# Multi-scale patch tokens, causal self-attention and tree feed-forward for sixteen images

A Trainium2 kernel in raw Bass, and a series of changes to it. Each change is traced through the code, then its result is given.

The kernel builds tokens for sixteen images from patches at three scales, runs twelve-head causal attention on each image, and ends with a 21-node output stage. Each engine has its own instruction stream, and counted semaphores order them; `Image.count` gives the count that an image and unit must reach. For attention, the PE writes nine units of scores per image into two alternating PSUM banks, the vector engine takes row maxima into `MX`, and these return as extra rows of `QS`. The scalar engine exponentiates a second, transposed set of scores from `T_BANK`, and the result is divided by row sums kept in column `HS` of `OB`. The token-building buffers live in `early`, which closes before `PT`, `X2` and the later buffers are allocated, so those share its space.

## The inputs

The reference program's inputs, by name, type and shape:

~~~text
x: float32 [16, 3, 64, 64]
L0_tok_W0: float32 [64, 48]
L0_tok_b0: float32 [64]
L0_tok_W1: float32 [64, 192]
L0_tok_b1: float32 [64]
L0_tok_W2: float32 [64, 768]
L0_tok_b2: float32 [64]
L0_tok_Wf: float32 [192, 192]
L0_tok_bf: float32 [192]
L0_tok_idx0: int32 [4096]
L0_tok_idx1: int32 [1024]
L0_tok_idx2: int32 [256]
L0_attn_W_attn: float32 [192, 576]
L0_attn_b_attn: float32 [576]
L0_attn_W_proj: float32 [192, 192]
L0_attn_b_proj: float32 [192]
L0_ffn_weights_in: float32 [21, 192]
L0_ffn_weights_out: float32 [21, 192]
~~~

## The kernel

This version passes the check below. Parts that the changes do not touch are left out, as marked.

~~~python
import concourse.bass as bass
from concourse import mybir
from contextlib import ExitStack
B, CH, IMG = 16, 3, 64
GP, EMB = 16, 64
D = 3 * EMB
S = IMG * IMG // GP
P = 128
TT = S // P
NT = B * TT
H, HS = 12, 16
HALF = D // 2
F0, F1, F2 = CH, 4 * CH, 16 * CH
T1, T2 = S // 4, S // 16
NODES = 21
NP = 32
QD = 4
BLOCKS = 2 * D // P
CHUNKS = (IMG // 2) ** 2 // P
OHRING = 3
NQ = NT // QD
XQ = 4
NH = NT // 2
KO = 6 * NODES
EPS = 1e-5
PARTS = 3
KQ = 6 * HS
KM = KQ + 2
G = 3
HG = H // G
SU = 9
VRING, RING = 4, 3
REST = D - P
SQ = 32
SCALE = 0.25
ROUNDS = (slice(2, 3), slice(0, 2))
TERMS = (((0, 1, 2), (3, 4), (5,)), ((0, 3, 5), (1, 4), (2,)))
def after(engine, semaphore, count):
    if count > 0:
        engine.wait_ge(semaphore, count)
class Image:
    def __init__(self, pair, off):
        self.pair, self.off = pair, off
        number = off if isinstance(pair, int) else None
        self.first, self.second, self.late, self.last = number == 0, number == 1, number == B - 2, number == B - 1
    def __add__(self, n):
        return Image(self.pair, self.off + n)
    def __sub__(self, n):
        return Image(self.pair, self.off - n)
    def count(self, per, more=0):
        return self.pair * (2 * per) + (self.off * per + more)
def vit_tower_kernel(nc, x0, x1, x2, ix0, ix2, w0, w1t, w2t, wft, bcol, bf,
                     wa, bqk, bvc, wp, bp, wint, wext, sel, identf, identb, maskq, interp, onesk, ix1r, iota,
                     out):
    fp32, bf16, i32 = mybir.dt.float32, mybir.dt.bfloat16, mybir.dt.int32
    ALU = mybir.AluOpType
    ACT = mybir.ActivationFunctionType
    AX = mybir.AxisListType
    ctx = ExitStack()
    with ctx:
        def sb(name, shape, dt=fp32):
            return ctx.enter_context(nc.sbuf_tensor(name, shape, dt))
        def sem(name):
            return ctx.enter_context(nc.semaphore(name))
        ID = sb("ID", [P, P])
        CARRY = sb("CARRY", [1, 2])
        WARM = sb("WARM", [1, 2])
        IDB = sb("IDB", [P, P], bf16)
        MASKQ = sb("MASKQ", [P, 4, P], bf16)
        W0S = sb("W0S", [EMB, GP * F0])
        W1S = sb("W1S", [HALF, 2, EMB])
        W2S = sb("W2S", [2 * F2, GP // 2, EMB])
        WFS = sb("WFS", [P, 3, D])
        WQ = sb("WQ", [P, 2, 2 * P])
        WV = sb("WV", [P, 2, P + D])
        WP = sb("WP", [P, 3, D])
        WIN = sb("WIN", [HALF, 2, NP])
        SEL = sb("SEL", [KO, PARTS])
        W6 = sb("W6", [KO, D], bf16)
        BC = sb("BC", [P, 3])
        BFB = sb("BFB", [P, D])
        BQK = sb("BQK", [P, BLOCKS])
        BVC = sb("BVC", [P, 2])
        BP = sb("BP", [P, D])
        BPV = sb("BPV", [P, D])
# ... lines 86 to 88 left out
        HT = sb("HT", [P, NT, D])
        ST = sb("ST", [P, NT, 6])
        MV = sb("MV", [P, NT, 2])
        VE = sb("VE", [P, NT])
        SD = sb("SD", [P, NT])
        RSTD = sb("RSTD", [P, NT])
        NMR = sb("NMR", [P, NT])
        XN = sb("XN", [P, TT, D])
        XNT = sb("XNT", [P, 2, S])
        PART = [sb(f"PART{i}", [P, BLOCKS, S], bf16) for i in range(2 * PARTS)]
        RES = sb("RES", [P, BLOCKS, S])
        QS = [sb(f"QS{i}", [KM, H, S], bf16) for i in range(RING)]
        KS = [sb(f"KS{i}", [KM, H, S], bf16) for i in range(RING)]
        VA = [sb(f"VA{i}", [P, TT, H, 32]) for i in range(VRING)]
        MX = sb("MX", [P, TT, H])
        MP = sb("MP", [P, G, TT, 2, HG], bf16)
        MT = sb("MT", [2 * HG, G, S], bf16)
        OB = sb("OB", [P, G, S // SQ, SQ])
        RC = sb("RC", [P, G, S // SQ])
        ON = sb("ON", [P, (S + P) // SQ, SQ])
        ONT = sb("ONT", [P, S + P])
        H2 = sb("H2", [P, TT, D])
        ST2 = sb("ST2", [P, TT, 6])
        with ExitStack() as early:
            tok = lambda name, shape, dt=fp32: early.enter_context(nc.sbuf_tensor(name, shape, dt))
# ... lines 114 to 118 left out
            X1 = tok("X1", [P, CHUNKS, F1 * B])
            IR = tok("IR", [P, GP * T1], i32)
            IOTA = tok("IOTA", [P, CHUNKS])
            OH = [tok(f"OH{i}", [P, GP * T1]) for i in range(OHRING)]
            E1 = tok("E1", [P, B * T1])
            E2 = tok("E2", [P, B * T2])
            Z2 = tok("Z2", [P, 2, D])
            LHB = tok("LHB", [P, TT, P])
            LH = tok("LH", [P, NT, P])
            RH = tok("RH", [P, B, D])
        WEX, WR = H2[0:KO, 0, :], H2[0:KO, 1, :]
        WPART = ON[0:KO, :, :].rearrange("p t d -> p (t d)").bitcast(bf16)[:, 0:PARTS * D].rearrange("p (n d) -> p n d", n=PARTS)
        PT = sb("PT", [P, SU, 512])
        X2 = sb("X2", [P, XQ * QD, D])
        X2T = [sb(f"X2T{i}", [HALF, 2, QD * P]) for i in range(2)]
        LGT = sb("LGT", [P, P])
        LG = sb("LG", [P, NT, NP])
        GE = sb("GE", [P, NT, NODES])
        SG = sb("SG", [P, NT, NODES])
        NS = sb("NS", [P, NT, NODES])
        RE = sb("RE", [P, NT, 22])
        QQ = sb("QQ", [P, NT, 10])
        QE = sb("QE", [P, NT, 12])
        CO = sb("CO", [P, NT, NODES])
        CR = sb("CR", [P, NT, NODES])
        C6 = sb("C6", [P, NT, KO], bf16)
        COT = [sb(f"COT{i}", [KO, QD * P], bf16) for i in range(2)]
        BANK = [ctx.enter_context(nc.psum_tensor(f"bank{i}", [P, 512], fp32)) for i in range(8)]
        ld_first = sem("ld_first")
        ht_ps, ht_ok = sem("ht_ps"), sem("ht_ok")
        ld_idx, ld_const, ld_interp, ld_z2 = sem("ld_idx"), sem("ld_const"), sem("ld_interp"), sem("ld_z2")
        g2_in = sem("g2_in")
        pt_ps, lh_ok, lhb_ok, rhc_ok = sem("pt_ps"), sem("lh_ok"), sem("lhb_ok"), sem("rhc_ok")
        ld_w6, ld_late, carry_init = sem("ld_w6"), sem("ld_late"), sem("carry_init")
        ld_row, oh_ok, oh_ps = sem("ld_row"), sem("oh_ok"), sem("oh_ps")
        x1_in = [sem(f"x1_in{i}") for i in range(CHUNKS)]
        g1a_ok, g1d_ok = sem("g1a_ok"), sem("g1d_ok")
        g0_in = [sem(f"g0_in{t}") for t in range(TT)]
        pe_a, pe_d = sem("pe_a"), sem("pe_d")
        act_a, dve_d = sem("act_a"), sem("dve_d")
# ... lines 159 to 163 left out
        third_ps, v_ps, v_ok = sem("third_ps"), sem("v_ps"), sem("v_ok")
        s_ps, max_ok, mh_ok, mp_ok, mt_ps, mt_ok = [
            sem(n) for n in ("s_ps", "max_ok", "mh_ok", "mp_ok", "mt_ps", "mt_ok")]
        st_ps, exp_ok, av_ps, ot_ok, cut_ok, carried = [sem(n) for n in ("st_ps", "exp_ok", "av_ps", "ot_ok", "cut_ok", "carried")]
        m_in = [sem(f"m_in{g}") for g in range(G)]
        rc_ok, on_ok, ont_ok, pj_ps, h2_ok = [
            sem(n) for n in ("rc_ok", "on_ok", "ont_ok", "pj_ps", "h2_ok")]
        w6_ok, x2p_ok, lgt_ok, lt_ps, ch_ok, cr_ok, cm_ok, c6_ok = [
            sem(n) for n in ("w6_ok", "x2p_ok", "lgt_ok", "lt_ps", "ch_ok", "cr_ok", "cm_ok", "c6_ok")]
        st2_ok, mv2_ok = sem("st2_ok"), sem("mv2_ok")
        ld_ones = sem("ld_ones")
        bpv_ps, bpv_ok, hb_ok = sem("bpv_ps"), sem("bpv_ok"), sem("hb_ok")
        x2_ok, x2t_ps, x2t_ok, lg_ps, lg_ok, ge_ok, tree = [
            sem(n) for n in ("x2_ok", "x2t_ps", "x2t_ok", "lg_ps", "lg_ok", "ge_ok", "tree")]
        co_ok, cot_ps, cot_ok, o_ps, o_ok = [
            sem(n) for n in ("co_ok", "cot_ps", "cot_ok", "o_ps", "o_ok")]
        out_ok = sem("out_ok")
        N_FIRST, N_CONST, N_LATE = 9, 5, 6
        S_BANK = [0, 1]
        T_BANK = [2, 3]
        O_BANK = [4, 5]
        MA, MB = 6, 7
        M_BANK = [MA, MA, O_BANK[1]]
        W_BANK = [O_BANK[0], O_BANK[0], MB]
        OUT_BANK = [2, 3, 6, 7]
        L_BANK = [O_BANK[0], MB]
        PAIRS = B // 2
        ORDER = ((0, 0), (0, 1), (0, 2), (0, 3), (1, 0), (0, 4), (0, 5), (0, 6), (0, 7)) + tuple((1, q) for q in range(1, PAIRS))
        HEADS, SECOND, OTHERS = slice(0, 2 * TT), slice(2 * TT, 4 * TT), slice(4 * TT, NT)
        def parts(b):
            return PART[PARTS * (b.off % 2):PARTS * (b.off % 2 + 1)]
        def pair(k):
            return 2 * ((k + 1) % 2) if k else 0
        block = ctx.enter_context(nc.Block())
        @block.sync
        def _(sp):
            for t, src in ((I2, ix2), (I0, ix0)):
                sp.dma_start(t[:, :], src).then_inc(ld_idx, 16)
            sp.dma_start(IR[:, :], ix1r.rearrange("(a n) -> a n", a=1).broadcast_to([P, GP * T1])).then_inc(ld_row, 16)
            sp.dma_start(IOTA[:, :], iota).then_inc(ld_row, 16)
            for s in range(CHUNKS):
                sp.dma_start(X1[:, s, :], x1[s * P:(s + 1) * P, :]).then_inc(x1_in[s], 16)
            sp.dma_start(LHB[:, :, :].rearrange("k t n -> k (t n)"), interp).then_inc(ld_interp, 16)
            sp.wait_ge(g2_in, 32)
            sp.dma_start(WEX, wext).then_inc(ld_w6, 16)
            sp.dma_start(SEL[:, :], sel).then_inc(ld_w6, 16)
            sp.dma_start(BQK[:, :], bqk).then_inc(ld_const, 16)
            sp.dma_start(WQ[:, 0, :], wa[0:P, 0:2 * P]).then_inc(ld_const, 16)
            sp.dma_start(WQ[REST:P, 1, :], wa[P:D, 0:2 * P]).then_inc(ld_const, 16)
            sp.dma_start(WV[:, 0, :], wa[REST:D, 2 * P:]).then_inc(ld_const, 16)
            sp.dma_start(WV[0:REST, 1, :], wa[0:REST, 2 * P:]).then_inc(ld_const, 16)
            sp.wait_ge(act_a, 6)
            for b in range(B):
                r = (b % 8) * T2
                sp.dma_start(RH[GP * F0:GP * F0 + T2, b, :], Z2[r:r + T2, b // 8, :]).then_inc(ld_z2, 16)
            sp.dma_start(BVC[:, :], bvc).then_inc(ld_late, 16)
            sp.dma_start(BP[:, :], bp.rearrange("(a n) -> a n", a=1).broadcast_to([P, D])).then_inc(ld_late, 16)
            sp.dma_start(WP[:, :, :], wp.rearrange("(k p) n -> p k n", k=3)).then_inc(ld_late, 16)
            sp.dma_start(IDB[:, :], identb).then_inc(ld_late, 16)
            sp.dma_start(MASKQ[:, :, :], maskq.rearrange("q (a k) -> q a k", a=1).broadcast_to([P, 4, P])).then_inc(ld_late, 16)
            sp.dma_start(WIN[:, :, :], wint.rearrange("(k p) n -> p k n", k=2)).then_inc(ld_late, 16)
            for i in range(RING):
                sp.dma_start(KS[i][KQ:KM, :, :].rearrange("r h s -> r (h s)"), onesk).then_inc(ld_ones, 16)
            def stack(f, w, n):
                sp.wait_ge((p0_ok, p1_ok, p2_ok)[n], f.count(2, 2))
                dst = (QS, KS)[w][f.off % RING]
                for k in TERMS[w][n]:
                    sp.dma_start(dst[HS * k:HS * (k + 1), :, :].rearrange("r h s -> r (h s)"),
                                 parts(f)[n][EMB * w:EMB * (w + 1), :, :].rearrange("p m s -> p (m s)")).then_inc(stacked[w][f.off % 2], 16)
            def maxima(b, g):
                sp.wait_ge(mt_ok, b.count(G, g + 1))
                sp.dma_start(QS[b.off % RING][KQ:KM, HG * g:HG * (g + 1), :], MT[:, g, :]).then_inc(m_in[g], 16)
            first = Image(0, 0)
            stack(first, 0, 0)
            for part in range(1, PARTS):
                for w in range(2):
                    stack(first, w, part)
# ... lines 241 to 262 left out
        def _(pool):
# ... lines 264 to 269 left out
            for t in range(TT):
                for g in range(GP):
                    j = t * GP + g
                    pool.indirect_dma_start(G0[:, t, F0 * g:F0 * (g + 1), :].rearrange("p f b -> p (f b)"), None, x0, bass.IndirectOffsetOnAxis(ap=I0[:, j:j + 1], axis=0)).then_inc(g0_in[t], 16)
            def low(b, w):
                pool.wait_ge(p1_ok, b.count(2, w + 1))
                pool.tensor_tensor(parts(b)[2][:, ROUNDS[w], :], RES[:, ROUNDS[w], :], parts(b)[1][:, ROUNDS[w], :], ALU.subtract).then_inc(p2_ok, 1)
            def biased(b):
                pool.wait_ge(xn_ok, b.count(1, 1))
                if b.first:
                    pool.wait_ge(bpv_ok, 1)
                hv = HT[:, TT * b.off:TT * (b.off + 1), :]
                pool.tensor_tensor(hv, hv, BPV[:, :].rearrange("p (a d) -> p a d", a=1).broadcast_to([P, TT, D]), ALU.add).then_inc(hb_ok, 1)
            def causal(b, g, own):
                n = 2 * g + own
                if not (b.first and n == 0):
                    pool.wait_ge(carried, b.count(6, n))
                pool.wait_ge(exp_ok, b.count(SU, 3 * g + 2 + own))
                pool.tensor_tensor(CARRY[:, 1:2], CARRY[:, 0:1], CARRY[:, 0:1], ALU.add).then_inc(carried, 1)
                for r in ([0, 1], [2])[own]:
                    n = 2 if r < 2 else 4
# ... lines 291 to 293 left out
            def normalise(b):
# ... lines 295 to 301 left out
                pool.tensor_tensor(rest, OB[:, 2, :, 0:HS].rearrange("p (t b) d -> p t b d", t=TT),
                                   RC[:, 2, :].rearrange("p (t b a) -> p t b a", t=TT, a=1).broadcast_to([P, TT, P // SQ, HS]), ALU.mult).then_inc(on_ok, 1)
            def step(b):
                f = b + 2
# ... lines 306 to 326 left out
            for k in range(2, NQ):
                if k == 4:
                    normalise(Image(0, B - 1))
                pool.wait_ge(nmr_ok, 4 if k < NQ - 1 else 5)
                if k >= XQ:
                    pool.wait_ge(x2t_ps, k - XQ + 1)
# ... lines 333 to 340 left out
        def _(act):
            act.dma_start(ID[:, :], identf).then_inc(ld_first, 16)
            for h in range(2):
                act.dma_start(W2S[h * F2:(h + 1) * F2, :, :],
# ... lines 345 to 348 left out
            act.dma_start(BC[:, :], bcol).then_inc(ld_first, 16)
            act.dma_start(BFB[:, :], bf.rearrange("(a n) -> a n", a=1).broadcast_to([P, D])).then_inc(ld_first, 16)
            act.dma_start(W1S[:, :, :], w1t.rearrange("(g f) e -> f g e", g=2)).then_inc(ld_first, 16)
            act.wait_ge(carry_init, 2)
            nc.scalar.activation(WARM[:, 0:1], WARM[:, 1:2], ACT.Sqrt)
            lh = LH[:, :, :].rearrange("k (b t) n -> k b t n", t=TT)
            def filters(t):
                nc.scalar.copy(lh[:, :, t, :], LHB[:, t, :].rearrange("k (a n) -> k a n", a=1).broadcast_to([P, B, P])).then_inc(lhb_ok, 1)
            act.wait_ge(ld_interp, 16)
            filters(0)
            filters(1)
            act.wait_ge(ld_first, 16 * N_FIRST)
            for q in range(4):
                act.wait_ge(pe_a, q + 1)
# ... lines 363 to 368 left out
            act.wait_ge(dve_d, 2)
            nc.scalar.copy(RH[0:GP * F0, :, :], C0[:, :].rearrange("p (a d) -> p a d", a=1).broadcast_to([GP * F0, B, D])).then_inc(rhc_ok, 1)
            def patches_t(t, q):
                act.wait_ge(pt_ps, 4 * t + q + 1)
                nc.scalar.copy(lh[0:GP * F0, 4 * q:4 * q + 4, t, :],
                               BANK[q % 2][0:GP * F0, :].rearrange("k (b n) -> k b n", b=4)).then_inc(lh_ok, 1)
            patches_t(0, 0)
            patches_t(0, 1)
            for j in (1, 3):
                act.wait_ge(oh_ps, CHUNKS)
                nc.scalar.copy(G1[:, 2 * F1 * j:2 * F1 * (j + 1), :].rearrange("p f b -> p (f b)"), BANK[4 + j][:, 0:2 * F1 * B]).then_inc(g1a_ok, 1)
            for n, q in enumerate((1, 3)):
# ... lines 381 to 386 left out
            def tokens(t, q):
                n = ORDER.index((t, q))
                act.wait_ge(ht_ps, n + 1)
                nc.scalar.copy(HT[:, :, :].rearrange("p (b t) d -> p b t d", t=TT)[:, 2 * q:2 * q + 2, t, :],
                               BANK[2 + n % 2][:, 0:2 * D].rearrange("p (b d) -> p b d", b=2)).then_inc(ht_ok, 1)
            def deviations(round_, tiles):
                act.wait_ge(var_ok, round_)
                nc.scalar.activation(SD[:, tiles], VE[:, tiles], ACT.Sqrt).then_inc(sd_ok, 1)
            def front(b):
                act.wait_ge(xt_ps, b.count(1, 1))
                nc.scalar.copy(XNT[:, :, :], BANK[O_BANK[1]][:, :].rearrange("p (k s) -> p k s", k=2)).then_inc(xnt_ok, 1)
            def norm(b):
                act.wait_ge(nmr_ok, 2 if b.off < 4 else 3)
                act.wait_ge(xt_ps, b.count(1))
                for t in range(TT):
                    k = TT * b.off + t
                    ins = nc.scalar.activation(XN[:, t, :], HT[:, k, :], ACT.Identity, bias=NMR[:, k:k + 1], scale=RSTD[:, k:k + 1])
                ins.then_inc(xn_ok, 1)
            def values(b):
                act.wait_ge(v_ps, b.count(1, 1))
                if b.first:
                    act.wait_ge(va_init, 2 * VRING)
                if b.off >= VRING:
                    act.wait_ge(av_ps, (b - VRING + 1).count(3))
                nc.scalar.copy(VA[b.off % VRING][:, :, :, 0:HS], BANK[MA][:, 0:2 * D].rearrange("p (t h d) -> p t h d", t=TT, h=H)).then_inc(v_ok, 1)
# ... lines 412 to 420 left out
            def middle(b, w):
                act.wait_ge(r_ok, b.count(2, w + 1))
                nc.scalar.copy(parts(b)[1][:, ROUNDS[w], :], RES[:, ROUNDS[w], :]).then_inc(p1_ok, 1)
            def exp(b, par, v):
                act.wait_ge(st_ps, b.count(SU, v + 1))
                if not b.first and v % 3 == 0:
                    act.wait_ge(av_ps, (b - 1).count(3, v // 3 + 1))
                nc.scalar.activation(PT[:, v, :], BANK[T_BANK[(SU * par + v) % 2]][:, :], ACT.Exp, scale=SCALE).then_inc(exp_ok, 1)
            def maxima(b, g):
                act.wait_ge(mt_ps, b.count(G, g + 1))
                nc.scalar.copy(MT[:, g, :], BANK[M_BANK[g]][0:2 * HG, 0:S // 2].bitcast(bf16)).then_inc(mt_ok, 1)
            def step(b, par):
                f = b + 2
# ... lines 434 to 497 left out
            front(first)
            act.wait_ge(ld_const, 16 * N_CONST)
            first_part(first, 0)
            first_part(first, 1)
# ... lines 502 to 526 left out
            def tokens_t(k):
                act.wait_ge(x2t_ps, k + 1)
                if k >= 2:
                    act.wait_ge(lg_ps, k - 1)
                for c in range(2):
                    nc.scalar.copy(X2T[k % 2][:, c, :], BANK[pair(k) + c][0:HALF, :]).then_inc(x2t_ok, 1)
            def logits_t(k):
                act.wait_ge(lg_ps, k + 1)
                if k >= 1:
                    act.wait_ge(lt_ps, k)
                nc.scalar.copy(LGT[:, :], BANK[O_BANK[1]][:, 0:P]).then_inc(lgt_ok, 1)
            def gelu(u):
                act.wait_ge(lg_ok, u + 1)
                rows = slice(u * NH, (u + 1) * NH)
                nc.scalar.activation(GE[:, rows, :], LG[:, rows, 0:NODES], ACT.Gelu).then_inc(ge_ok, 1)
            def coefficient_parts(u):
                rows = slice(u * NH, (u + 1) * NH)
                act.wait_ge(co_ok, u + 1)
                nc.scalar.copy(C6[:, rows, 0:3 * NODES].rearrange("p t (a n) -> p t a n", a=3),
                               CO[:, rows, :].rearrange("p t (a n) -> p t a n", a=1).broadcast_to([P, NH, 3, NODES])).then_inc(ch_ok, 1)
                act.wait_ge(cr_ok, u + 1)
                nc.scalar.copy(C6[:, rows, 3 * NODES:5 * NODES].rearrange("p t (a n) -> p t a n", a=2),
                               CR[:, rows, :].rearrange("p t (a n) -> p t a n", a=1).broadcast_to([P, NH, 2, NODES])).then_inc(cm_ok, 1)
            def coefficients_t(k):
                act.wait_ge(cot_ps, k + 1)
                if k >= 2:
                    act.wait_ge(o_ps, 2 * (k - 1))
                nc.scalar.copy(COT[k % 2][:, :], BANK[k % 2][0:KO, 0:QD * P // 2].bitcast(bf16)).then_inc(cot_ok, 1)
# ... lines 555 to 582 left out
        def _(dve):
# ... lines 584 to 587 left out
            for s in range(CHUNKS):
                after(dve, oh_ps, s - OHRING + 1)
                nc.vector.tensor_scalar(OH[s % OHRING][:, :], IR[:, :], IOTA[:, s:s + 1], None, ALU.is_equal).then_inc(oh_ok, 1)
            dve.wait_ge(ld_first, 16 * N_FIRST)
            dve.wait_ge(pe_d, 1)
            nc.vector.tensor_tensor(BFB[:, :], BANK[2][:, 0:D], BFB[:, :], ALU.add).then_inc(dve_d, 1)
            dve.wait_ge(pe_d, 2)
            nc.vector.tensor_copy(C0[:, :], BANK[3][0:GP * F0, 0:D]).then_inc(dve_d, 1)
# ... lines 596 to 605 left out
            for n in range(1, PARTS):
                dve.wait_ge(w6_ok, 4 + n)
                nc.vector.scalar_tensor_tensor(W6[:, :], WPART[:, n, :], SEL[:, n:n + 1], W6[:, :], ALU.mult, ALU.add).then_inc(w6_ok, 1)
            dve.wait_ge(oh_ps, CHUNKS)
            for j in (0, 2):
                nc.vector.tensor_copy(G1[:, 2 * F1 * j:2 * F1 * (j + 1), :].rearrange("p f b -> p (f b)"), BANK[4 + j][:, 0:2 * F1 * B]).then_inc(g1d_ok, 1)
# ... lines 612 to 615 left out
            def sums(q):
                dve.wait_ge(pe_d, 5 + q)
                nc.vector.tensor_tensor(RH[T1:P, 2 * q:2 * q + 2, :], BANK[4 + q % 4][T1:P, 0:2 * D].rearrange("p (b d) -> p b d", b=2),
                                        BFB[T1:P, :].rearrange("p (a d) -> p a d", a=1).broadcast_to([T1, 2, D]), ALU.add).then_inc(dve_d, 1)
            done = [0]
            def statistics(t, q):
                dve.wait_ge(ht_ok, ORDER.index((t, q)) + 1)
                for b in (2 * q, 2 * q + 1):
                    nc.vector.bn_stats(ST[:, TT * b + t, :], HT[:, TT * b + t, :]).then_inc(stat, 1)
                    done[0] += 1
            def variances(tiles):
                nc.vector.tensor_scalar(VE[:, tiles], MV[:, tiles, 1], EPS, None, ALU.add).then_inc(var_ok, 1)
            def aggregate(tiles):
                dve.wait_ge(stat, done[0])
                for k in range(tiles.start, tiles.stop):
                    nc.vector.bn_aggr(MV[:, k, :], ST[:, k, :]).then_inc(stat, 1)
                    done[0] += 1
                dve.wait_ge(stat, done[0])
                variances(tiles)
            def rstd(round_, tiles):
                dve.wait_ge(sd_ok, round_)
                nc.vector.reciprocal(RSTD[:, tiles], SD[:, tiles]).then_inc(rstd_ok, 1)
                dve.wait_ge(rstd_ok, round_)
                nc.vector.scalar_tensor_tensor(NMR[:, tiles], MV[:, tiles, 0], -1.0, RSTD[:, tiles], ALU.mult, ALU.mult).then_inc(nmr_ok, 1)
            def norm(b):
                dve.wait_ge(nmr_ok, 1 if b.off < 2 else 2)
                if not b.first:
                    dve.wait_ge(xt_ps, b.count(1))
                for t in range(TT):
                    k = TT * b.off + t
                    ins = nc.vector.tensor_scalar(XN[:, t, :], HT[:, k, :], RSTD[:, k:k + 1], NMR[:, k:k + 1], ALU.mult, ALU.add)
                ins.then_inc(xn_ok, 1)
            def row_max(b, par, u):
                dve.wait_ge(s_ps, b.count(SU, u + 1))
                if u % 3 == 0 and not b.first:
                    dve.wait_ge(mp_ok, (b - 1).count(G, u // 3 + 1))
                bank = BANK[S_BANK[(SU * par + u) % 2]]
                g, r = u // 3, u % 3
                if r == 0:
                    nc.vector.reduce_max(MX[:, 0, HG * g:HG * (g + 1)], bank[:, :].rearrange("p (h k) -> p h k", h=4), AX.X).then_inc(max_ok, 1)
                else:
                    nc.vector.reduce_max(MX[:, 1, HG * g + 2 * r - 2:HG * g + 2 * r], bank[:, :].rearrange("p (h k) -> p h k", h=2), AX.X).then_inc(max_ok, 1)
            def rest(b, w):
                dve.wait_ge(p0_ok, b.count(2, w + 1))
                if b.second:
                    dve.wait_ge(p2_ok, 2)
                elif not b.first:
                    dve.wait_ge(p2_ok, (b - 1).count(2, w + 1))
                bank, blocks = (BANK[MB], (0, 1)) if w else (BANK[O_BANK[1]], (2,))
                for n, m in enumerate(blocks):
                    ins = nc.vector.scalar_tensor_tensor(RES[:, m, :], bank[:, n * S:(n + 1) * S], BQK[:, m:m + 1], parts(b)[0][:, m, :],
                                                         ALU.add, ALU.subtract)
                ins.then_inc(r_ok, 1)
            def heads_by_token(b, late):
                dve.wait_ge(av_ps, b.count(3, 3 if late else 2))
                if not b.first:
                    dve.wait_ge(on_ok, (b - 1).count(2, 2))
                if late:
                    src, dst = BANK[MB][:, 0:S], OB[:, 2, :, :]
                    nc.vector.transpose(dst.rearrange("p b r -> p (b r)"), src).then_inc(ot_ok, 1)
                else:
                    src, dst = BANK[O_BANK[0]][:, :], OB[:, 0:2, :, :]
                    nc.vector.transpose(dst.rearrange("p g b r -> p (g b r)"), src).then_inc(ot_ok, 1)
            def over_sums(b):
                dve.wait_ge(ot_ok, b.count(2, 2))
                nc.vector.reciprocal(RC[:, :, :], OB[:, :, :, HS]).then_inc(rc_ok, 1)
            def heads_by_row(b):
                dve.wait_ge(on_ok, b.count(2, 2))
                if not b.first:
                    dve.wait_ge(pj_ps, (b - 1).count(1, 1))
                nc.vector.transpose(ONT[:, :], ON[:, :, :].rearrange("p b r -> p (b r)")).then_inc(ont_ok, 1)
            def minus_max(b, g):
                dve.wait_ge(max_ok, b.count(SU, 3 * g + 3))
                if not b.first:
                    dve.wait_ge(mt_ps, (b - 1).count(G, g + 1))
# ... lines 691 to 694 left out
            def residual(b):
                dve.wait_ge(pj_ps, b.count(1, 1))
                dve.wait_ge(hb_ok, b.count(1, 1))
                hv = HT[:, TT * b.off:TT * (b.off + 1), :]
                nc.vector.tensor_tensor(hv, BANK[MA][:, 0:2 * D].rearrange("p (t d) -> p t d", t=2), hv, ALU.add).then_inc(h2_ok, 1)
            def residual_statistics(b):
                dve.wait_ge(h2_ok, b.count(1, 1))
                for t in range(TT):
                    nc.vector.bn_stats(ST2[:, t, :], HT[:, TT * b.off + t, :]).then_inc(st2_ok, 1)
                dve.wait_ge(st2_ok, b.count(2, 2))
                for t in range(TT):
                    nc.vector.bn_aggr(MV[:, TT * b.off + t, :], ST2[:, t, :]).then_inc(mv2_ok, 1)
# ... lines 707 to 756 left out
            def first_low():
                dve.wait_ge(p1_ok, 2)
                dve.wait_ge(p2_ok, 1)
                nc.vector.tensor_tensor(PART[2][:, ROUNDS[1], :], RES[:, ROUNDS[1], :], PART[1][:, ROUNDS[1], :], ALU.subtract).then_inc(p2_ok, 1)
# ... lines 761 to 777 left out
            dve.wait_ge(bpv_ps, 1)
            nc.vector.tensor_tensor(BPV[:, :], BANK[O_BANK[0]][:, 0:D], BP[:, :], ALU.add).then_inc(bpv_ok, 1)
            statistics(0, 4)
            statistics(0, 5)
# ... lines 782 to 803 left out
            def norm2(k):
                dve.wait_ge(nmr_ok, 4 if k < NQ - 1 else 5)
                if k >= XQ:
                    dve.wait_ge(x2t_ps, k - XQ + 1)
                for j in range(QD * k, QD * k + (2 if k >= 2 else 4)):
                    ins = nc.vector.tensor_scalar(X2[:, j % (XQ * QD), :], HT[:, j, :], RSTD[:, j:j + 1], NMR[:, j:j + 1], ALU.mult, ALU.add)
                ins.then_inc(x2_ok, 1)
            links = [0]
            def link(ins):
                links[0] += 1
                ins.then_inc(tree, 1)
                dve.wait_ge(tree, links[0])
            def copy_logits(u):
                rows = slice(u * NH, (u + 1) * NH)
                dve.wait_ge(lt_ps, (u + 1) * NQ // 2)
                nc.vector.tensor_copy(LG[:, rows, :], BANK[L_BANK[u]][:, :].rearrange("p (t n) -> p t n", t=NH)).then_inc(lg_ok, 1)
# ... lines 820 to 846 left out
            def output(k):
                for j in range(2 * k, 2 * k + 2):
                    dve.wait_ge(o_ps, j + 1)
                    h = HT[:, 2 * j:2 * j + 2, :].rearrange("p t d -> p (t d)")
                    nc.vector.tensor_tensor(h, BANK[OUT_BANK[j % 4]][:, 0:2 * D], h, ALU.add).then_inc(o_ok, 1)
            norm2(0)
            norm2(1)
# ... lines 854 to 884 left out
        def _(pe):
            def pick(s):
                pe.wait_ge(x1_in[s], 16)
                pe.wait_ge(oh_ok, s + 1)
                for j in range(GP // 2):
                    ins = nc.tensor.matmul(BANK[4 + j // 2][:, (j % 2) * F1 * B:(j % 2 + 1) * F1 * B], OH[s % OHRING][:, j * P:(j + 1) * P], X1[:, s, :],
                                           start=s == 0 and j % 2 == 0, stop=s == CHUNKS - 1, skip_group_check=True)
                ins.then_inc(oh_ps, 1)
            def second_t(q):
                for j in range(4):
                    ins = nc.tensor.transpose(BANK[q][0:2 * F2, j * P:(j + 1) * P], G2[:, :, 4 * q + j], ID[:, :])
                ins.then_inc(pe_a, 1)
            def first_t(q):
                for j in range(4):
                    ins = nc.tensor.transpose(BANK[(2, 3, 0, 1)[q]][0:HALF, j * P:(j + 1) * P], G1[:, :, 4 * q + j], ID[:, :])
                ins.then_inc((pe_d, pe_a)[q % 2], 1)
            def patches_t(t, q):
                if q == 0:
                    pe.wait_ge(g0_in[t], 16 * GP)
                if t == 0 and q < 2:
                    pe.wait_ge(act_a, 5 + q)
# ... lines 906 to 925 left out
            pick(1)
            pe.wait_ge(ld_first, 16 * N_FIRST)
            pe.wait_ge(g2_in, 32)
            for q in range(4):
# ... lines 930 to 942 left out
            ins.then_inc(pe_a, 1)
            nc.tensor.matmul(BANK[2][:, 0:D], BC[0:EMB, 0:1].broadcast_to([EMB, P]), WFS[0:EMB, 0, :], start=True, stop=True).then_inc(pe_d, 1)
            nc.tensor.matmul(BANK[3][0:GP * F0, 0:D], W0S[:, :], WFS[0:EMB, 0, :], start=True, stop=True).then_inc(pe_d, 1)
            pick(5)
# ... lines 947 to 1011 left out
            def third_wide(b):
                if b.off >= 3:
                    pe.wait_ge(mt_ok, (b - 2).count(G))
                nc.tensor.matmul(BANK[O_BANK[1]][:, 0:S], WV[:, 0, 0:P], XNT[:, 1, :], start=True, stop=False, skip_group_check=True)
            def narrow(b):
# ... lines 1017 to 1023 left out
                nc.tensor.matmul(BANK[O_BANK[1]][:, 0:S], WV[0:REST, 1, 0:P], XNT[0:REST, 0, :],
                                 start=False, stop=True, skip_group_check=True).then_inc(third_ps, 1)
            def project(b):
                pe.wait_ge(ont_ok, b.count(1, 1))
                if b.off + 2 < B:
                    pe.wait_ge(mt_ok, (b + 2).count(G, 2))
                else:
                    pe.wait_ge(h2_ok, b.off)
                for t in range(TT):
                    nc.tensor.matmul(BANK[MA][:, t * D:(t + 1) * D], ONT[:, t * P:(t + 1) * P], WP[:, 0, :], start=t == 0, stop=False, skip_group_check=True)
                for t in range(TT):
                    ins = nc.tensor.matmul(BANK[MA][:, t * D:(t + 1) * D], ONT[:, S:S + P], WP[:, 1 + t, :], start=False, stop=True, skip_group_check=True)
                ins.then_inc(pj_ps, 1)
            def scores(b, par, u):
                n = SU * par + u
                if b.first:
                    if u >= 2:
                        pe.wait_ge(max_ok, u - 1)
                else:
                    pe.wait_ge(max_ok, b.count(SU, u - 1))
                bank = BANK[S_BANK[n % 2]]
                g, r = u // 3, u % 3
                if r == 0:
                    for j in range(HG):
                        h = HG * g + j
                        nc.tensor.matmul(bank[:, j * P:(j + 1) * P], QS[b.off % RING][0:KQ, h, 0:P], KS[b.off % RING][0:KQ, h, 0:P], start=j == 0, stop=False)
                    nc.tensor.matmul(bank[:, :], IDB[:, :], MASKQ[:, :, :].rearrange("p a k -> p (a k)"), start=False, stop=True).then_inc(s_ps, 1)
                else:
                    for j in range(2):
                        h = HG * g + 2 * (r - 1) + j
                        nc.tensor.matmul(bank[:, j * S:(j + 1) * S], QS[b.off % RING][0:KQ, h, P:S], KS[b.off % RING][0:KQ, h, :], start=j == 0, stop=False)
                    nc.tensor.matmul(bank[:, :].rearrange("p (h k) -> p h k", h=2)[:, :, P:S], IDB[:, :], MASKQ[:, 0:2, :],
                                     start=False, stop=True).then_inc(s_ps, 1)
            def max_t(b, g):
                pe.wait_ge(mp_ok, b.count(G, g + 1))
                if g == 0:
                    if b.off + 2 < B:
                        pe.wait_ge(v_ok, 2 if b.first else b.off + 3)
                    else:
                        pe.wait_ge(h2_ok, b.off - 2)
                elif g == 1:
                    if b.first:
                        pe.wait_ge(v_ok, 3)
                    else:
                        pe.wait_ge(mt_ok, b.count(G, 1))
                elif b.off + 3 < B:
                    pe.wait_ge(xnt_ok, b.off + 4)
                elif b.off + 2 < B:
                    pe.wait_ge(r_ok, (b + 2).count(2, 1))
                else:
                    pe.wait_ge(mt_ok, b.count(G))
                for t in range(TT):
                    ins = nc.tensor.transpose(BANK[M_BANK[g]][0:2 * HG, t * P // 2:(t + 1) * P // 2].bitcast(bf16),
                                              MP[:, g, t, :, :].rearrange("p a h -> p (a h)"), IDB[:, :])
                ins.then_inc(mt_ps, 1)
# ... lines 1079 to 1157 left out
            def first_step():
# ... lines 1159 to 1190 left out
                scores_t(first, 0, 5)
            def heads(b):
                queries_wide(b)
                third_wide(b)
                values_wide(b)
                narrow(b)
# ... lines 1197 to 1217 left out
            xn_t(first)
            pe.wait_ge(ld_late, 16 * N_LATE)
            nc.tensor.matmul(BANK[O_BANK[0]][:, 0:D], BVC[:, 0:1].broadcast_to([P, P]), WP[:, 0, :], start=True, stop=False)
            nc.tensor.matmul(BANK[O_BANK[0]][:, 0:D], BVC[:, 1:2].broadcast_to([P, P]), WP[:, 1, :], start=False, stop=True).then_inc(bpv_ps, 1)
            pe.wait_ge(ld_const, 16 * N_CONST)
            heads(first)
            tokens(0, 7)
# ... lines 1225 to 1230 left out
            heads(second)
            pe.wait_ge(ld_ones, 16 * RING)
            pe.wait_ge(lh_ok, 8)
            first_step()
# ... lines 1235 to 1237 left out
            def tokens_t(k):
# ... lines 1239 to 1241 left out
                if k == 0:
                    pe.wait_ge(max_ok, SU * B)
                elif k == 2:
                    pe.wait_ge(exp_ok, SU * B)
# ... lines 1246 to 1263 left out
            def logits_back(k):
                pe.wait_ge(lgt_ok, k + 1)
                u = k // (NQ // 2)
                if k % (NQ // 2) == 0:
                    pe.wait_ge(ot_ok, 2 * B - 1 + u)
                c = k % (NQ // 2) * P
                nc.tensor.transpose(BANK[L_BANK[u]][:, c:c + P], LGT[:, :], ID[:, :]).then_inc(lt_ps, 1)
# ... lines 1271 to 1322 left out
def _interp(length):
    import numpy as np
    pos = np.clip((np.arange(S, dtype=np.float32) + np.float32(0.5)) * np.float32(length / S) - np.float32(0.5), 0, length - 1)
    lo = np.floor(pos).astype(np.int32)
    hi = np.minimum(lo + 1, length - 1)
    w = (pos - lo).astype(np.float32)
    m = np.zeros((length, S), np.float32)
    np.add.at(m, (lo, np.arange(S)), np.float32(1) - w)
    np.add.at(m, (hi, np.arange(S)), w)
    return m
def kernel(x, L0_tok_W0, L0_tok_b0, L0_tok_W1, L0_tok_b1, L0_tok_W2, L0_tok_b2, L0_tok_Wf, L0_tok_bf,
# ... lines 1334 to 1339 left out
    def patches(p):
        h = IMG // p
        t = x.reshape(B, CH, h, p, h, p).transpose(2, 4, 3, 5, 1, 0)
        return t.reshape(h * h, B * p * p * CH)
    def by_width(a):
        n = a.ndim - 1
        by = a.reshape(a.shape[:-1] + (2, H // BLOCKS, BLOCKS, HS))
        return by.transpose(*range(n), n + 2, n, n + 3, n + 1).reshape(a.shape)
    def by_lane(a, n):
        h = a.reshape((G, HG, HS) + a.shape[1:])
        rows = np.zeros((HG, 2, HS) + a.shape[1:], np.float32)
        if n == 0:
            rows[:, 0], rows[:, 1] = h[0], h[1]
        else:
            rows[:, n - 1] = h[2]
        return rows.reshape((P,) + a.shape[1:])
# ... lines 1356 to 1359 left out
    bf16 = mybir.dt.np(mybir.dt.bfloat16)
    tri = np.tril(np.ones((P, P), bool))
    masked = np.float32(-2.0 ** 126)
    arrays = {
        "x0": patches(1), "x1": patches(2), "x2": patches(4),
        "ix0": i0.reshape(TT, P, GP).transpose(1, 0, 2).reshape(P, TT * GP),
        "ix2": i2.reshape(T2, 2, GP // 2).transpose(2, 0, 1).reshape(P, 2),
        "w0": np.asarray(L0_tok_W0), "w1t": np.asarray(L0_tok_W1).T, "w2t": np.asarray(L0_tok_W2).T,
        "wft": np.asarray(L0_tok_Wf).T, "bcol": np.concatenate([np.stack([np.asarray(v) for v in (L0_tok_b0, L0_tok_b1, L0_tok_b2)], 1), np.zeros((P - EMB, 3), np.float32)]),
        "bf": np.asarray(L0_tok_bf),
        "wa": np.concatenate([by_width(w_attn[:, :2 * D]), w_attn[:, 2 * D:]], 1), "bqk": by_width(b_attn[:2 * D]).reshape(BLOCKS, P).T,
        "bvc": np.stack([by_lane(b_attn[2 * D:], 0), by_lane(b_attn[2 * D:], 1)], 1),
        "wp": np.concatenate([by_lane(np.asarray(L0_attn_W_proj), n) for n in range(3)]), "bp": np.asarray(L0_attn_b_proj),
        "wint": np.concatenate([win, np.zeros((NP - NODES, D), np.float32)]).T,
        "wext": np.concatenate([wout] * 6),
        "sel": np.repeat(np.eye(PARTS, dtype=np.float32)[[0, 1, 2, 0, 1, 0]], NODES, 0),
        "identf": np.eye(P, dtype=np.float32), "identb": np.eye(P, dtype=np.float32).astype(bf16),
        "maskq": np.where(tri, np.float32(0), masked).astype(bf16),
        "interp": np.concatenate([np.zeros((GP * F0, S), np.float32), _interp(T2), _interp(T1)]),
        "onesk": np.ones((2, H * S), np.float32).astype(bf16),
        "ix1r": i1.reshape(T1, 2, GP // 2).transpose(2, 1, 0).reshape(GP * T1),
        "iota": np.arange(CHUNKS * P, dtype=np.float32).reshape(CHUNKS, P).T,
    }
    arrays = {n: np.ascontiguousarray(a) for n, a in arrays.items()}
    nc = bacc.Bacc("TRN2", target_bir_lowering=False, num_devices=1)
    args = [nc.dram_tensor(n, a.shape, mybir.dt.from_np(a.dtype), kind="ExternalInput").ap() for n, a in arrays.items()]
    out = nc.dram_tensor("out", (B * S, D), mybir.dt.float32, kind="ExternalOutput").ap()
    vit_tower_kernel(nc, *args, out)
    r = run_bass_kernel_spmd(nc, [arrays], core_ids=[0])
    return r.results[0]["out"].reshape(B, S, D)
~~~

## The check

Each version is built for the chip and then run in the instruction-level simulator with its race detector on. The run must end, and the outputs must be finite and agree with the reference within bounds. A version can fail by a data race (a PSUM bank conflict among them), a semaphore race, a deadlock, NaN or inf, wrong values, a read of memory that it has not written, or a refusal by the build. The simulator fills memory that was never written with NaN and refuses most reads of bytes that still belong to an earlier tile.

## Change 1, to the kernel above

~~~diff
--- before.py
+++ after.py
@@ -1046,7 +1046,10 @@
                 if r == 0:
                     for j in range(HG):
                         h = HG * g + j
-                        nc.tensor.matmul(bank[:, j * P:(j + 1) * P], QS[b.off % RING][0:KQ, h, 0:P], KS[b.off % RING][0:KQ, h, 0:P], start=j == 0, stop=False)
+                        ins = nc.tensor.matmul(bank[:, j * P:(j + 1) * P], QS[b.off % RING][0:KQ, h, 0:P], KS[b.off % RING][0:KQ, h, 0:P], start=j == 0, stop=g == 0 and j == HG - 1)
+                    if g == 0:
+                        ins.then_inc(s_ps, 1)
+                        return
                     nc.tensor.matmul(bank[:, :], IDB[:, :], MASKQ[:, :, :].rearrange("p a k -> p (a k)"), start=False, stop=True).then_inc(s_ps, 1)
                 else:
                     for j in range(2):
~~~

The change ends `scores` for unit 0 of head group 0 after its four score matmuls, so the `MASKQ` matmul is no longer issued there. Two things are to be checked: whether `s_ps` still rises once per unit, on the last matmul into the bank, and whether a maximum in `MX` taken over all 128 keys still leaves the softmax right.

Unit 0 of group 0 issues four matmuls into the 512 columns of one bank. `start=j == 0` clears the written-bits of that bank, so the other three overwrite their own 128 columns, and the fourth carries `ins.then_inc(s_ps, 1)` before the return. The Trainium skill's page on TensorE states that matmuls complete in program order, so this increment covers all four. The other eight units still raise `s_ps` on their `MASKQ` matmul: nine per image, as `b.count(SU, u + 1)` in `row_max` expects.

`exp` reads `T_BANK`, banks 2 and 3. The dropped mask went into `S_BANK`, banks 0 and 1, from which `row_max` fills `MX`. So only the maxima of four heads for rows 0 to 127 change, and a maximum over more keys is never smaller. It is one number per row and scales the weighted values and the sum in `OB[:, :, :, HS]` alike; multiplying by `RC` cancels it. With `SCALE` 0.25, underflow needs a gap near 350, far beyond 16-term products of projected normalised rows at ordinary weight sizes.

Verdict: it passes the check.

Result: the version passed the check.

## Change 2, on top of change 1

~~~diff
--- before.py
+++ after.py
@@ -33,6 +33,7 @@
 REST = D - P
 SQ = 32
 SCALE = 0.25
+LOWEST = -3.0e38
 ROUNDS = (slice(2, 3), slice(0, 2))
 TERMS = (((0, 1, 2), (3, 4), (5,)), ((0, 3, 5), (1, 4), (2,)))
 def after(engine, semaphore, count):
@@ -50,7 +51,7 @@
     def count(self, per, more=0):
         return self.pair * (2 * per) + (self.off * per + more)
 def vit_tower_kernel(nc, x0, x1, x2, ix0, ix2, w0, w1t, w2t, wft, bcol, bf,
-                     wa, bqk, bvc, wp, bp, wint, wext, sel, identf, identb, maskq, interp, onesk, ix1r, iota,
+                     wa, bqk, bvc, wp, bp, wint, wext, sel, identf, identb, maskq, maskv, interp, onesk, ix1r, iota,
                      out):
     fp32, bf16, i32 = mybir.dt.float32, mybir.dt.bfloat16, mybir.dt.int32
     ALU = mybir.AluOpType
@@ -67,6 +68,7 @@
         WARM = sb("WARM", [1, 2])
         IDB = sb("IDB", [P, P], bf16)
         MASKQ = sb("MASKQ", [P, 4, P], bf16)
+        MASKV = sb("MASKV", [P, S], bf16)
         W0S = sb("W0S", [EMB, GP * F0])
         W1S = sb("W1S", [HALF, 2, EMB])
         W2S = sb("W2S", [2 * F2, GP // 2, EMB])
@@ -131,6 +133,7 @@
         PT = sb("PT", [P, SU, 512])
         X2 = sb("X2", [P, XQ * QD, D])
         X2T = [sb(f"X2T{i}", [HALF, 2, QD * P]) for i in range(2)]
+        JUNK = X2[:, :, :].rearrange("p t d -> p (t d)")
         LGT = sb("LGT", [P, P])
         LG = sb("LG", [P, NT, NP])
         GE = sb("GE", [P, NT, NODES])
@@ -178,7 +181,7 @@
         co_ok, cot_ps, cot_ok, o_ps, o_ok = [
             sem(n) for n in ("co_ok", "cot_ps", "cot_ok", "o_ps", "o_ok")]
         out_ok = sem("out_ok")
-        N_FIRST, N_CONST, N_LATE = 9, 5, 6
+        N_FIRST, N_CONST, N_LATE = 9, 5, 7
         S_BANK = [0, 1]
         T_BANK = [2, 3]
         O_BANK = [4, 5]
@@ -212,16 +215,23 @@
             sp.dma_start(WQ[REST:P, 1, :], wa[P:D, 0:2 * P]).then_inc(ld_const, 16)
             sp.dma_start(WV[:, 0, :], wa[REST:D, 2 * P:]).then_inc(ld_const, 16)
             sp.dma_start(WV[0:REST, 1, :], wa[0:REST, 2 * P:]).then_inc(ld_const, 16)
+            sp.wait_ge(g0_in[0], 2 * 16)
+            sp.dma_start(BVC[:, :], bvc).then_inc(ld_late, 16)
+            sp.wait_ge(g0_in[0], 4 * 16)
+            sp.dma_start(BP[:, :], bp.rearrange("(a n) -> a n", a=1).broadcast_to([P, D])).then_inc(ld_late, 16)
+            sp.wait_ge(g0_in[0], 6 * 16)
+            sp.dma_start(WP[:, :, :], wp.rearrange("(k p) n -> p k n", k=3)).then_inc(ld_late, 16)
+            sp.wait_ge(g0_in[0], 8 * 16)
+            sp.dma_start(IDB[:, :], identb).then_inc(ld_late, 16)
+            sp.wait_ge(g0_in[0], 10 * 16)
+            sp.dma_start(MASKQ[:, :, :], maskq.rearrange("q (a k) -> q a k", a=1).broadcast_to([P, 4, P])).then_inc(ld_late, 16)
+            sp.wait_ge(g0_in[0], 12 * 16)
+            sp.dma_start(WIN[:, :, :], wint.rearrange("(k p) n -> p k n", k=2)).then_inc(ld_late, 16)
+            sp.dma_start(MASKV[:, :], maskv).then_inc(ld_late, 16)
             sp.wait_ge(act_a, 6)
             for b in range(B):
                 r = (b % 8) * T2
                 sp.dma_start(RH[GP * F0:GP * F0 + T2, b, :], Z2[r:r + T2, b // 8, :]).then_inc(ld_z2, 16)
-            sp.dma_start(BVC[:, :], bvc).then_inc(ld_late, 16)
-            sp.dma_start(BP[:, :], bp.rearrange("(a n) -> a n", a=1).broadcast_to([P, D])).then_inc(ld_late, 16)
-            sp.dma_start(WP[:, :, :], wp.rearrange("(k p) n -> p k n", k=3)).then_inc(ld_late, 16)
-            sp.dma_start(IDB[:, :], identb).then_inc(ld_late, 16)
-            sp.dma_start(MASKQ[:, :, :], maskq.rearrange("q (a k) -> q a k", a=1).broadcast_to([P, 4, P])).then_inc(ld_late, 16)
-            sp.dma_start(WIN[:, :, :], wint.rearrange("(k p) n -> p k n", k=2)).then_inc(ld_late, 16)
             for i in range(RING):
                 sp.dma_start(KS[i][KQ:KM, :, :].rearrange("r h s -> r (h s)"), onesk).then_inc(ld_ones, 16)
             def stack(f, w, n):
@@ -651,7 +661,17 @@
                     dve.wait_ge(mp_ok, (b - 1).count(G, u // 3 + 1))
                 bank = BANK[S_BANK[(SU * par + u) % 2]]
                 g, r = u // 3, u % 3
-                if r == 0:
+                if g == 0:
+                    if b.first and r == 0:
+                        dve.wait_ge(ld_late, 16 * N_LATE)
+                    t, keys, heads = (0, P, HG) if r == 0 else (1, S, 2)
+                    for j in range(heads):
+                        h = j if r == 0 else 2 * (r - 1) + j
+                        n = (2 * r + j) * S if r else j * P
+                        ins = nc.vector.tensor_tensor_reduce(JUNK[:, n:n + keys], bank[:, j * keys:(j + 1) * keys], MASKV[:, S - keys:S], 1.0, LOWEST,
+                                                             ALU.add, ALU.max, MX[:, t, h:h + 1])
+                    ins.then_inc(max_ok, 1)
+                elif r == 0:
                     nc.vector.reduce_max(MX[:, 0, HG * g:HG * (g + 1)], bank[:, :].rearrange("p (h k) -> p h k", h=4), AX.X).then_inc(max_ok, 1)
                 else:
                     nc.vector.reduce_max(MX[:, 1, HG * g + 2 * r - 2:HG * g + 2 * r], bank[:, :].rearrange("p (h k) -> p h k", h=2), AX.X).then_inc(max_ok, 1)
@@ -1054,7 +1074,10 @@
                 else:
                     for j in range(2):
                         h = HG * g + 2 * (r - 1) + j
-                        nc.tensor.matmul(bank[:, j * S:(j + 1) * S], QS[b.off % RING][0:KQ, h, P:S], KS[b.off % RING][0:KQ, h, :], start=j == 0, stop=False)
+                        ins = nc.tensor.matmul(bank[:, j * S:(j + 1) * S], QS[b.off % RING][0:KQ, h, P:S], KS[b.off % RING][0:KQ, h, :], start=j == 0, stop=g == 0 and j == 1)
+                    if g == 0:
+                        ins.then_inc(s_ps, 1)
+                        return
                     nc.tensor.matmul(bank[:, :].rearrange("p (h k) -> p h k", h=2)[:, :, P:S], IDB[:, :], MASKQ[:, 0:2, :],
                                      start=False, stop=True).then_inc(s_ps, 1)
             def max_t(b, g):
@@ -1378,6 +1401,7 @@
         "sel": np.repeat(np.eye(PARTS, dtype=np.float32)[[0, 1, 2, 0, 1, 0]], NODES, 0),
         "identf": np.eye(P, dtype=np.float32), "identb": np.eye(P, dtype=np.float32).astype(bf16),
         "maskq": np.where(tri, np.float32(0), masked).astype(bf16),
+        "maskv": np.concatenate([np.zeros((P, P), np.float32), np.where(tri, np.float32(0), masked)], 1).astype(bf16),
         "interp": np.concatenate([np.zeros((GP * F0, S), np.float32), _interp(T2), _interp(T1)]),
         "onesk": np.ones((2, H * S), np.float32).astype(bf16),
         "ix1r": i1.reshape(T1, 2, GP // 2).transpose(2, 1, 0).reshape(GP * T1),
~~~

The change masks head group 0 in `row_max` through `MASKV` and `JUNK` instead of on the PE, and issues the `ld_late` loads earlier, paced by counts of `g0_in[0]`. Two things are to be checked: whether each count of `g0_in[0]` waited for is well defined with several gathers in flight, and whether `JUNK` covers only bytes whose earlier readers have finished.

The Pool queue issues `GP` = 16 gathers for `t` = 0 in a row, each with `.then_inc(g0_in[t], 16)` and no wait between them, so all can be in flight. The Trainium skill's page on DMA states that each of the 16 engines posts +1 as its own share lands, and that an intermediate value does not tell which bytes have landed. The first added wait is `sp.wait_ge(g0_in[0], 2 * 16)`. A count of 32 can be two whole gathers, or two engines through all sixteen gathers while fourteen engines have posted nothing. Later gathers can meet the wait as well as the first two, so it is a semaphore race, ahead of the `BVC` load. The waits from 64 to 192 repeat the fault.

A chip would not be harmed: the loads into `BVC` and its successors use nothing gathered.

The used columns of `JUNK` span bytes 18432 to 24576 of the space `early` gives back, below `LH` and `RH`. The vector queue passes `dve.wait_ge(oh_ps, CHUNKS)` before writing there, so `X1` and `OH` are finished with.

Verdict: it fails with a semaphore race.

Result: the version failed with a semaphore race.

~~~text
SemaphoreRace: SP (I-74) waits for semaphore $128 g0_in0 >= 32, which can be met by Pool (I-530) (incremented it to 16), Pool (I-533) (incremented it to 32) and also by Pool (I-572) (incremented it to 240), Pool (I-575) (incremented it to 256): on hardware the wait may pass after either.
~~~

## Change 3, on top of change 1

~~~diff
--- before.py
+++ after.py
@@ -33,6 +33,7 @@
 REST = D - P
 SQ = 32
 SCALE = 0.25
+LOWEST = -3.0e38
 ROUNDS = (slice(2, 3), slice(0, 2))
 TERMS = (((0, 1, 2), (3, 4), (5,)), ((0, 3, 5), (1, 4), (2,)))
 def after(engine, semaphore, count):
@@ -50,7 +51,7 @@
     def count(self, per, more=0):
         return self.pair * (2 * per) + (self.off * per + more)
 def vit_tower_kernel(nc, x0, x1, x2, ix0, ix2, w0, w1t, w2t, wft, bcol, bf,
-                     wa, bqk, bvc, wp, bp, wint, wext, sel, identf, identb, maskq, interp, onesk, ix1r, iota,
+                     wa, bqk, bvc, wp, bp, wint, wext, sel, identf, identb, maskq, maskv, interp, onesk, ix1r, iota,
                      out):
     fp32, bf16, i32 = mybir.dt.float32, mybir.dt.bfloat16, mybir.dt.int32
     ALU = mybir.AluOpType
@@ -67,6 +68,7 @@
         WARM = sb("WARM", [1, 2])
         IDB = sb("IDB", [P, P], bf16)
         MASKQ = sb("MASKQ", [P, 4, P], bf16)
+        MASKV = sb("MASKV", [P, S], bf16)
         W0S = sb("W0S", [EMB, GP * F0])
         W1S = sb("W1S", [HALF, 2, EMB])
         W2S = sb("W2S", [2 * F2, GP // 2, EMB])
@@ -131,6 +133,7 @@
         PT = sb("PT", [P, SU, 512])
         X2 = sb("X2", [P, XQ * QD, D])
         X2T = [sb(f"X2T{i}", [HALF, 2, QD * P]) for i in range(2)]
+        JUNK = X2[:, :, :].rearrange("p t d -> p (t d)")
         LGT = sb("LGT", [P, P])
         LG = sb("LG", [P, NT, NP])
         GE = sb("GE", [P, NT, NODES])
@@ -178,7 +181,7 @@
         co_ok, cot_ps, cot_ok, o_ps, o_ok = [
             sem(n) for n in ("co_ok", "cot_ps", "cot_ok", "o_ps", "o_ok")]
         out_ok = sem("out_ok")
-        N_FIRST, N_CONST, N_LATE = 9, 5, 6
+        N_FIRST, N_CONST, N_LATE = 9, 5, 7
         S_BANK = [0, 1]
         T_BANK = [2, 3]
         O_BANK = [4, 5]
@@ -212,16 +215,23 @@
             sp.dma_start(WQ[REST:P, 1, :], wa[P:D, 0:2 * P]).then_inc(ld_const, 16)
             sp.dma_start(WV[:, 0, :], wa[REST:D, 2 * P:]).then_inc(ld_const, 16)
             sp.dma_start(WV[0:REST, 1, :], wa[0:REST, 2 * P:]).then_inc(ld_const, 16)
+            sp.wait_ge(oh_ps, 1)
+            sp.dma_start(BVC[:, :], bvc).then_inc(ld_late, 16)
+            sp.wait_ge(oh_ps, 2)
+            sp.dma_start(BP[:, :], bp.rearrange("(a n) -> a n", a=1).broadcast_to([P, D])).then_inc(ld_late, 16)
+            sp.wait_ge(oh_ps, 3)
+            sp.dma_start(WP[:, :, :], wp.rearrange("(k p) n -> p k n", k=3)).then_inc(ld_late, 16)
+            sp.wait_ge(oh_ps, 4)
+            sp.dma_start(IDB[:, :], identb).then_inc(ld_late, 16)
+            sp.wait_ge(oh_ps, 5)
+            sp.dma_start(MASKQ[:, :, :], maskq.rearrange("q (a k) -> q a k", a=1).broadcast_to([P, 4, P])).then_inc(ld_late, 16)
+            sp.wait_ge(oh_ps, 6)
+            sp.dma_start(WIN[:, :, :], wint.rearrange("(k p) n -> p k n", k=2)).then_inc(ld_late, 16)
+            sp.dma_start(MASKV[:, :], maskv).then_inc(ld_late, 16)
             sp.wait_ge(act_a, 6)
             for b in range(B):
                 r = (b % 8) * T2
                 sp.dma_start(RH[GP * F0:GP * F0 + T2, b, :], Z2[r:r + T2, b // 8, :]).then_inc(ld_z2, 16)
-            sp.dma_start(BVC[:, :], bvc).then_inc(ld_late, 16)
-            sp.dma_start(BP[:, :], bp.rearrange("(a n) -> a n", a=1).broadcast_to([P, D])).then_inc(ld_late, 16)
-            sp.dma_start(WP[:, :, :], wp.rearrange("(k p) n -> p k n", k=3)).then_inc(ld_late, 16)
-            sp.dma_start(IDB[:, :], identb).then_inc(ld_late, 16)
-            sp.dma_start(MASKQ[:, :, :], maskq.rearrange("q (a k) -> q a k", a=1).broadcast_to([P, 4, P])).then_inc(ld_late, 16)
-            sp.dma_start(WIN[:, :, :], wint.rearrange("(k p) n -> p k n", k=2)).then_inc(ld_late, 16)
             for i in range(RING):
                 sp.dma_start(KS[i][KQ:KM, :, :].rearrange("r h s -> r (h s)"), onesk).then_inc(ld_ones, 16)
             def stack(f, w, n):
@@ -651,7 +661,17 @@
                     dve.wait_ge(mp_ok, (b - 1).count(G, u // 3 + 1))
                 bank = BANK[S_BANK[(SU * par + u) % 2]]
                 g, r = u // 3, u % 3
-                if r == 0:
+                if g == 0:
+                    if b.first and r == 0:
+                        dve.wait_ge(ld_late, 16 * N_LATE)
+                    t, keys, heads = (0, P, HG) if r == 0 else (1, S, 2)
+                    for j in range(heads):
+                        h = j if r == 0 else 2 * (r - 1) + j
+                        n = (2 * r + j) * S if r else j * P
+                        ins = nc.vector.tensor_tensor_reduce(JUNK[:, n:n + keys], bank[:, j * keys:(j + 1) * keys], MASKV[:, S - keys:S], 1.0, LOWEST,
+                                                             ALU.add, ALU.max, MX[:, t, h:h + 1])
+                    ins.then_inc(max_ok, 1)
+                elif r == 0:
                     nc.vector.reduce_max(MX[:, 0, HG * g:HG * (g + 1)], bank[:, :].rearrange("p (h k) -> p h k", h=4), AX.X).then_inc(max_ok, 1)
                 else:
                     nc.vector.reduce_max(MX[:, 1, HG * g + 2 * r - 2:HG * g + 2 * r], bank[:, :].rearrange("p (h k) -> p h k", h=2), AX.X).then_inc(max_ok, 1)
@@ -1054,7 +1074,10 @@
                 else:
                     for j in range(2):
                         h = HG * g + 2 * (r - 1) + j
-                        nc.tensor.matmul(bank[:, j * S:(j + 1) * S], QS[b.off % RING][0:KQ, h, P:S], KS[b.off % RING][0:KQ, h, :], start=j == 0, stop=False)
+                        ins = nc.tensor.matmul(bank[:, j * S:(j + 1) * S], QS[b.off % RING][0:KQ, h, P:S], KS[b.off % RING][0:KQ, h, :], start=j == 0, stop=g == 0 and j == 1)
+                    if g == 0:
+                        ins.then_inc(s_ps, 1)
+                        return
                     nc.tensor.matmul(bank[:, :].rearrange("p (h k) -> p h k", h=2)[:, :, P:S], IDB[:, :], MASKQ[:, 0:2, :],
                                      start=False, stop=True).then_inc(s_ps, 1)
             def max_t(b, g):
@@ -1378,6 +1401,7 @@
         "sel": np.repeat(np.eye(PARTS, dtype=np.float32)[[0, 1, 2, 0, 1, 0]], NODES, 0),
         "identf": np.eye(P, dtype=np.float32), "identb": np.eye(P, dtype=np.float32).astype(bf16),
         "maskq": np.where(tri, np.float32(0), masked).astype(bf16),
+        "maskv": np.concatenate([np.zeros((P, P), np.float32), np.where(tri, np.float32(0), masked)], 1).astype(bf16),
         "interp": np.concatenate([np.zeros((GP * F0, S), np.float32), _interp(T2), _interp(T1)]),
         "onesk": np.ones((2, H * S), np.float32).astype(bf16),
         "ix1r": i1.reshape(T1, 2, GP // 2).transpose(2, 1, 0).reshape(GP * T1),
~~~

The change masks head group 0 in `row_max` through `MASKV` and `JUNK` instead of on the PE, and issues the `ld_late` loads earlier, paced by counts of `oh_ps`. Two things are to be checked: whether `oh_ps` reaches each count without any load queued behind that wait, and whether `JUNK` covers only bytes whose earlier readers have finished.

Each `pick(s)` raises `oh_ps` by one, on its last matmul, so `pick(0)` to `pick(5)` supply counts 1 to 6. A pick waits for `x1_in[s]` and `oh_ok`; the loads of `X1`, `IR` and `IOTA` stand higher in the SP queue. The PE's waits for `ld_first` and `g2_in` rest on ACT's loads and Pool's gathers. Behind the new waits stand loads for `ld_late`, `ld_z2` and `ld_ones`. The PE waits for `ld_late` after `xn_t(first)` and for `ld_ones` before `first_step()`. `sums`, which completes `RH`, needs `pe_d` at 5, past the increments of `first_t`, whose `G1` needs all eight picks. No circle forms, and seven loads give 112 = `16 * N_LATE`.

`JUNK` starts 18432 bytes into the space `early` gives back, after `PT`, and its 1536 used columns end at 24576. `LHB` ends no lower than 30240, so `LH` and `RH` lie above. `X1` and `OH` are done once the vector queue passes `dve.wait_ge(oh_ps, CHUNKS)`, and the PE's earlier reads finish before the scores that raise `s_ps`. ACT reads `C0` before the copies that raise `lh_ok`, which the PE awaits at 8 before `first_step()`. `norm2(0)` and `norm2(1)` rewrite these columns later, behind their wait for `nmr_ok` at 4, which a vector instruction after the last `row_max` raises.

Verdict: it passes the check.

Result: the version passed the check.

## Change 4, on top of change 3

~~~diff
--- before.py
+++ after.py
@@ -225,7 +225,6 @@
             sp.dma_start(IDB[:, :], identb).then_inc(ld_late, 16)
             sp.wait_ge(oh_ps, 5)
             sp.dma_start(MASKQ[:, :, :], maskq.rearrange("q (a k) -> q a k", a=1).broadcast_to([P, 4, P])).then_inc(ld_late, 16)
-            sp.wait_ge(oh_ps, 6)
             sp.dma_start(WIN[:, :, :], wint.rearrange("(k p) n -> p k n", k=2)).then_inc(ld_late, 16)
             sp.dma_start(MASKV[:, :], maskv).then_inc(ld_late, 16)
             sp.wait_ge(act_a, 6)
@@ -1066,10 +1065,7 @@
                 if r == 0:
                     for j in range(HG):
                         h = HG * g + j
-                        ins = nc.tensor.matmul(bank[:, j * P:(j + 1) * P], QS[b.off % RING][0:KQ, h, 0:P], KS[b.off % RING][0:KQ, h, 0:P], start=j == 0, stop=g == 0 and j == HG - 1)
-                    if g == 0:
-                        ins.then_inc(s_ps, 1)
-                        return
+                        nc.tensor.matmul(bank[:, j * P:(j + 1) * P], QS[b.off % RING][0:KQ, h, 0:P], KS[b.off % RING][0:KQ, h, 0:P], start=j == 0, stop=False)
                     nc.tensor.matmul(bank[:, :], IDB[:, :], MASKQ[:, :, :].rearrange("p a k -> p (a k)"), start=False, stop=True).then_inc(s_ps, 1)
                 else:
                     for j in range(2):
~~~

The change removes the wait for `oh_ps` at 6 before the `WIN` load, and restores the `MASKQ` matmul for unit 0 of head group 0, whose scores `row_max` also masks with `MASKV`. Two things are to be checked: whether the `WIN` and `MASKV` loads need no ordering from that wait, and whether scores masked twice stay finite and give the right maxima.

`WIN` and `MASKV` are declared with `sb` before `early` opens, so their bytes belong to no staging buffer that a pick reads. Each is written by one `dma_start`. The PE queue stops at `pe.wait_ge(ld_late, 16 * N_LATE)` before `heads(first)`, and the vector queue stops at the same count before the first `tensor_tensor_reduce` reads `MASKV`. Seven loads of 16 make exactly 112, so that count means that all have landed. The removed wait at 6 only spaced the loads out, and the waits at 1 to 5 still stand on picks that need nothing queued behind them.

Unit 0 of group 0 receives the triangle once through `IDB` and `MASKQ` and once through columns 128 to 255 of `MASKV`. A forbidden key ends near 2 * -8.5e37 = -1.7e38, within fp32 and above `LOWEST`; an allowed key gets 0 twice. The diagonal key is always allowed, so the maximum is a true score. The restored `MASKQ` matmul is the last into the bank and carries the unit's one `s_ps` increment.

Verdict: it passes the check.

Result: the version passed the check.

## Change 5, on top of change 3

~~~diff
--- before.py
+++ after.py
@@ -225,13 +225,18 @@
             sp.dma_start(IDB[:, :], identb).then_inc(ld_late, 16)
             sp.wait_ge(oh_ps, 5)
             sp.dma_start(MASKQ[:, :, :], maskq.rearrange("q (a k) -> q a k", a=1).broadcast_to([P, 4, P])).then_inc(ld_late, 16)
-            sp.wait_ge(oh_ps, 6)
             sp.dma_start(WIN[:, :, :], wint.rearrange("(k p) n -> p k n", k=2)).then_inc(ld_late, 16)
             sp.dma_start(MASKV[:, :], maskv).then_inc(ld_late, 16)
             sp.wait_ge(act_a, 6)
             for b in range(B):
                 r = (b % 8) * T2
                 sp.dma_start(RH[GP * F0:GP * F0 + T2, b, :], Z2[r:r + T2, b // 8, :]).then_inc(ld_z2, 16)
+            sp.dma_start(BVC[:, :], bvc).then_inc(ld_late, 16)
+            sp.dma_start(BP[:, :], bp.rearrange("(a n) -> a n", a=1).broadcast_to([P, D])).then_inc(ld_late, 16)
+            sp.dma_start(WP[:, :, :], wp.rearrange("(k p) n -> p k n", k=3)).then_inc(ld_late, 16)
+            sp.dma_start(IDB[:, :], identb).then_inc(ld_late, 16)
+            sp.dma_start(MASKQ[:, :, :], maskq.rearrange("q (a k) -> q a k", a=1).broadcast_to([P, 4, P])).then_inc(ld_late, 16)
+            sp.dma_start(WIN[:, :, :], wint.rearrange("(k p) n -> p k n", k=2)).then_inc(ld_late, 16)
             for i in range(RING):
                 sp.dma_start(KS[i][KQ:KM, :, :].rearrange("r h s -> r (h s)"), onesk).then_inc(ld_ones, 16)
             def stack(f, w, n):
~~~

The change removes the wait for `oh_ps` at 6 and issues the loads of `BVC`, `BP`, `WP`, `IDB`, `MASKQ` and `WIN` again after the `RH` copies, on `ld_late`, with `N_LATE` unchanged. Two things are to be checked: whether `ld_late` at `16 * N_LATE` means that all these buffers have landed, and whether the second writes are ordered against every reader.

`ld_late` receives seven loads before `sp.wait_ge(act_a, 6)` and six more after the `RH` copies, 13 * 16 = 208 in all. The PE and `row_max` wait for `16 * N_LATE` = 112. Nine engines that have posted for all thirteen loads give 117 while the other seven have posted nothing, so 112 no longer means that the buffers have landed. On a chip a reader could see stale partitions.

The first `BVC` load is issued after `oh_ps` reaches 1. The second follows waits for `oh_ps` up to 5 and `act_a` at 6, and SP waits for no count of `ld_late` in between. Both are DMAs on SP's queue, and the Trainium skill's page on DMA states that a later write there may finish before an earlier one. Two writes of `BVC` are therefore unordered, which is a data race.

`BVC` heads the repeated loads, so this pair is met before the pairs on `BP` to `WIN` and before any reader, since the PE reads `BVC` only after `xn_t(first)`. Both copies carry the same bytes; the harm is in the count.

Verdict: it fails with a data race.

Result: the version failed with a data race.

~~~text
RaceCondition: Single-core race (core 0)
WRITE(BVC) without proper synchronization with prior op WRITE(BVC) that updates ld_late to 16, but this WRITE only waited on ld_late >= 0. Both are SDMA packets (numbered per (queue, engine) ring, over the whole run, in the order their producers registered them): prior is packets on HWDGE queue of SP (qSPDynamicHW) engines 0,1,2,3,4,5,6,7,8,9,10,11,12,13,14,15 (#20 on engine 0); current is packets on HWDGE queue of SP (qSPDynamicHW) engines 0,1,2,3,4,5,6,7,8,9,10,11,12,13,14,15 (#43 on engine 0): same ring (engine 0), but no packet from #20 up to (not including) #43 carries DMB or WB, and a bi [cut]
[cut]
~~~
